# A change to a kernel

A Trainium2 kernel in raw Bass. Each change is traced through the code before it is run; then its result is given, and at the end why.

## The inputs

From the reference program:

~~~python
kernel_name = 'mk_gnn_preln_d4_gnn_r32_743ca8'
~~~

The reference program's inputs, by name, type and shape:

~~~text
x: float32 [625, 512]
src: int32 [20000]
dst: int32 [20000]
edge_type_10: int32 [20000]
edge_weight: float32 [20000]
node_vec1: float32 [625, 1]
L0_gnn_W1: float32 [512, 512]
L0_gnn_b1: float32 [512]
L0_gnn_W2: float32 [512, 512]
L0_gnn_b2: float32 [512]
L1_gnn_W1: float32 [512, 64]
L1_gnn_b1: float32 [64]
L1_gnn_W2: float32 [64, 512]
L1_gnn_b2: float32 [512]
L2_gnn_f_w1: float32 [64, 16]
L2_gnn_f_b1: float32 [16]
L2_gnn_f_w2: float32 [16, 16]
L2_gnn_f_b2: float32 [16]
L2_gnn_s1_w: float32 [4, 16, 512]
L2_gnn_s1_b: float32 [4, 512]
L2_gnn_b1_w: float32 [4, 16, 512]
L2_gnn_b1_b: float32 [4, 512]
L2_gnn_wq: float32 [4, 512, 512]
L2_gnn_bq: float32 [4, 512]
L2_gnn_wk: float32 [4, 512, 512]
L2_gnn_bk: float32 [4, 512]
L2_gnn_wv: float32 [4, 512, 512]
L2_gnn_bv: float32 [4, 512]
L2_gnn_wo: float32 [4, 512, 512]
L2_gnn_bo: float32 [4, 512]
L2_gnn_s2_w: float32 [4, 16, 512]
L2_gnn_s2_b: float32 [4, 512]
L2_gnn_b2_w: float32 [4, 16, 512]
L2_gnn_b2_b: float32 [4, 512]
L2_gnn_m_w1: float32 [4, 512, 512]
L2_gnn_m_b1: float32 [4, 512]
L2_gnn_m_w2: float32 [4, 512, 512]
L2_gnn_m_b2: float32 [4, 512]
L3_gnn_Wq: float32 [2, 512, 512]
L3_gnn_bq: float32 [2, 512]
L3_gnn_Wk: float32 [2, 512, 512]
L3_gnn_bk: float32 [2, 512]
L3_gnn_Wv: float32 [2, 512, 512]
L3_gnn_bv: float32 [2, 512]
L3_gnn_Ws: float32 [2, 512, 512]
L3_gnn_bs: float32 [2, 512]
L3_gnn_W1: float32 [512, 1024]
L3_gnn_b1: float32 [1024]
L3_gnn_W2: float32 [1024, 512]
L3_gnn_b2: float32 [512]
L3_gnn_ln_g: float32 [512]
L3_gnn_ln_b: float32 [512]
~~~

## The kernel

This version passes the check below. Parts that the changes do not touch are left out, as marked.

~~~python
from contextlib import ExitStack
import concourse.bass as bass
import numpy as np
from concourse import mybir
FP32, F32R = mybir.dt.float32, mybir.dt.float32r
BF16, FP16, I32 = mybir.dt.bfloat16, mybir.dt.float16, mybir.dt.int32
ALU = mybir.AluOpType
ACT = mybir.ActivationFunctionType
N, D, E = 625, 512, 20000
TILES, R = 5, 125
C = D // 128
H2 = 314
W = 2 * H2
# ... lines 14 to 25 left out
ET = E // R
CHUNKS = 5
CT = ET // CHUNKS
PACK = 4096.0
ROUND = 1.5 * 2 ** 23
class Jobs:
    def __init__(self, ring, names, times=1):
# ... lines 33 to 35 left out
        self.before = list(counts)
        self.uses = [sum(i % SLOTS == s for i in range(len(names))) for s in range(SLOTS)]
        counts[:] = [b + times * n for b, n in zip(counts, self.uses)]
    def count(self, name, it):
        s, k = self.at[name]
        return it * self.uses[s] + (self.before[s] + k)
    def wait_filled(self, eng, name, it=0):
        s = self.at[name][0]
        eng.wait_ge(self.filled[s], self.count(name, it) + 1)
        return s
    def wait_drained(self, eng, name, it=0):
        eng.wait_ge(self.drained[self.at[name][0]], self.count(name, it) + 1)
    def acquire(self, eng, name, it=0):
        n = self.count(name, it)
        if not isinstance(n, int) or n > 0:
            eng.wait_ge(self.drained[self.at[name][0]], n)
        return self.at[name][0]
class Steps:
    def __init__(self, sem, per_body=0):
        self.sem, self.per_body, self.n, self.it = sem, per_body, 0, 0
    def body(self, it):
        assert isinstance(it, int) and it == 0 or self.n in (0, self.per_body), (self.sem, self.n)
        self.it, self.n = it, 0
    def done(self, ins):
        ins.then_inc(self.sem, 1)
        self.n += 1
    def wait(self, eng):
        eng.wait_ge(self.sem, self.it * self.per_body + self.n)
# ... lines 64 to 83 left out
def build(nc, a, out):
    sizes = dict(res=10240, mask=12576, w0=16384, w1=16384, w2=16384, yt=20480, qk=20096, v=20480,
                 p=12576, pt=25120, ot=20096, ws=8192, cond=2528, rows=6144, small=4096)
# ... lines 87 to 91 left out
    def sb(name, region, shape, dtype=FP32, skip=0):
        return nc.alloc_sbuf_tensor_at(name, shape, dtype, offset=at[region] + skip, align_bytes=16)
# ... lines 94 to 103 left out
    def wide(s, p0=0, p1=128):
        return ps[s][p0:p1, :].rearrange("p (a b) -> p a b", a=2)[:, :, 0:H2]
# ... lines 106 to 134 left out
    vtmp = sb("vtmp", "ot", [R, 2, D])
# ... lines 136 to 142 left out
    pt = pair("pt", "pt", [R, TILES, W])
    ot = pair("ot", "ot", [128, C, W])
    rows = [sb(f"row{n}", "rows", [R, D], FP32, n * D * 4) for n in range(3)]
    cond = sb("cond", "cond", [128, W], F32R)
    ws_raw = sb("ws_raw", "ws", [128, 2, D])
    ws = sb("ws", "ws", [128, 2, D], F32R, 2 * D * 4)
    def sem(name):
        return nc.alloc_semaphore(name)
# ... lines 151 to 153 left out
    def own(eng):
        eng.sem_inc(s_own, 1)
# ... lines 156 to 165 left out
    def pe_wide(pe, jobs, name, it, lhs, rhs, count, m=128, ready=None, parts=(0, 1)):
        s = jobs.acquire(pe, name, it) if 0 in parts else jobs.at[name][0]
        for half in parts:
            ins = matmul3(pe, ps[s][0:m, 512 * half:512 * half + H2], lhs,
                          lambda j, kk: rhs(j, kk)[:, H2 * half:H2 * half + H2], count, None if half else ready)
        if 1 in parts:
            ins.then_inc(jobs.filled[s], 1)
    def pe_natural(pe, jobs, name, it, lhs, rhs, count, ready=None):
# ... lines 174 to 178 left out
            ins = pe.transpose(ps[s][0:rows_out, 128 * b:128 * b + rows_in], source(b),
                               ident[0:rows_in, 0:rows_in])
        ins.then_inc(jobs.filled[s], 1)
    def t_slice(t):
        return slice(t * R, (t + 1) * R)
    def proj(weights, act):
        return (lambda c: (lambda i, kk: weights[i][:, kk, c * 128:(c + 1) * 128])), (lambda j, kk: act[j][:, kk, :])
    def split_weights(pool, steps, slot, split_sem, pieces=range(C), cols=D):
        for kk in pieces:
            own(pool)
            steps.done(pool.tensor_scalar(w[slot][0][:, kk, 0:cols], w_raw[slot][:, kk, 0:cols], 1.0, 1.0,
                                          ALU.mult, ALU.mult))
            steps.wait(pool)
            pool.tensor_tensor(w[slot][1][:, kk, 0:cols], w_raw[slot][:, kk, 0:cols],
                               w[slot][0][:, kk, 0:cols].bitcast(FP32), ALU.subtract).then_inc(split_sem, 1)
    def dve_stats(dve, steps, t, source, stats_done):
        steps.done(dve.bn_stats(stats[:, t, :], source))
        steps.wait(dve)
        own(dve)
        dve.bn_aggr(mv[:, t, :], stats[:, t, :]).then_inc(stats_done, 1)
    def pool_rstd(pool, steps, t, rstd_done):
        own(pool)
        steps.done(pool.tensor_scalar(rstd[:, t:t + 1], mv[:, t, 1:2], EPS, 1.0, ALU.add, ALU.mult))
        steps.wait(pool)
        steps.done(pool.tensor_tensor(rstd[:, t:t + 1], rstd[:, t:t + 1], neg_half[:, :], ALU.pow))
        steps.wait(pool)
        own(pool)
        pool.tensor_scalar(nmr[:, t:t + 1], mv[:, t, 0:1], rstd[:, t:t + 1], -1.0, ALU.mult,
                           ALU.mult).then_inc(rstd_done, 1)
    def act_hi(act, jobs, name, it, out_ap, in_ap, hi_done, bias=0.0):
        jobs.wait_filled(act, name, it)
        act.activation(out_ap, in_ap, ACT.Identity, bias=bias).then_inc(hi_done, 1)
    def pe_scores(pe, jobs, h, t, it, qs, ks, r0, r1):
        pe_wide(pe, jobs, f"s{h}_{t}", it, lambda i, kk: qs[i][r0:r1, t_slice(t)], lambda j, kk: ks[j][r0:r1, :], 1, R)
    def pe_prob_transposes(pe, jobs, u, it, units, scaled):
        pe.wait_ge(scaled, it * units + u + 1)
        pe_transposes(pe, jobs, f"t{u // TILES}_{u % TILES}", it,
                      lambda b: prob[:, u % RING_P, b * R:(b + 1) * R], TILES, R, R)
    def pe_values(pe, jobs, h, c, it):
        for part, tile in ((0, 2), (1, TILES - 1)):
            jobs.wait_drained(pe, f"t{h}_{tile}", it)
            if part == 0:
                own(pe)
            pe_wide(pe, jobs, f"pv{h}", it, lambda i, kk: v[i][:, kk, c * 128:(c + 1) * 128],
                    lambda j, kk: pt[j][:, kk, :], TILES, parts=(part,))
    def dve_scores(dve, jobs, u, it, scale):
        name = f"s{u // TILES}_{u % TILES}"
        s = jobs.wait_filled(dve, name, it)
        o = u % SMALL_RING
        own(dve)
        dve.tensor_tensor_reduce(out=halves(prob[:, u % RING_P, :]), in0=wide(s, 0, R),
                                 in1=halves(mask[:, u % TILES, :]), scale=-scale, scalar=1e20, op0=ALU.add,
                                 op1=ALU.min, accum_out=low[:, o:o + 1]).then_inc(jobs.drained[s], 1)
    def act_exp(act, jobs, u, it, exp_done):
        jobs.wait_drained(act, f"s{u // TILES}_{u % TILES}", it)
        o = u % SMALL_RING
        act.activation(prob[:, u % RING_P, :], prob[:, u % RING_P, :], ACT.Exp, bias=low[:, o:o + 1], scale=-1.0,
                       accum_out=denom[:, o:o + 1]).then_inc(exp_done, 1)
    def dve_inverse(dve, steps, u, it, units, exp_done, rinv_done):
        dve.wait_ge(exp_done, it * units + u + 1)
        o = u % SMALL_RING
        steps.done(dve.tensor_scalar(rinv[:, o:o + 1], denom[:, o:o + 1], 1e-16, None, ALU.add))
        steps.wait(dve)
        dve.reciprocal(rinv[:, o:o + 1], rinv[:, o:o + 1]).then_inc(rinv_done, 1)
    def pool_scale(pool, u, it, units, rinv_done, scaled):
        pool.wait_ge(rinv_done, it * units + u + 1)
        o = u % SMALL_RING
        own(pool)
        pool.tensor_scalar(prob[:, u % RING_P, :], prob[:, u % RING_P, :], rinv[:, o:o + 1], 1.0, ALU.mult,
                           ALU.mult).then_inc(scaled, 1)
    def pt_view(part, t):
        return pt[part][:, :, t_slice(t)]
    cnt = sb("cnt", "p", [R, TILES, W])
    ids = [sb(n, "rows", [R, ET], I32, skip) for n, skip in (("dst_i", 0), ("src_i", 640))]
    dstf = sb("dstf", "rows", [R, ET], FP32, 1280)
    srcf = sb("srcf", "rows", [R, ET], FP32, 1920)
    srcm = sb("srcm", "rows", [R, ET], FP32, 2560)
    srcv = sb("srcv", "rows", [R, ET], FP32, 3200)
    upper = sb("upper", "rows", [R, ET], FP32, 3840)
    node = sb("node", "qk", [R, W], FP16)
# ... lines 259 to 275 stand in the diff
    s_ws0 = [sem(f"l0_w{n}_split") for n in range(3)]
    def column(dst, src):
        return dst, src
    with nc.Block() as block:
        @block.sync
        def _(sp):
            sp.dma_start(ids[0][:], a["dst"].rearrange("(p t) -> p t", t=ET)).then_inc(s_ids, 16)
            sp.dma_start(ids[1][:], a["src"].rearrange("(p t) -> p t", t=ET)).then_inc(s_ids, 16)
            sp.dma_start(x[:], a["x"].rearrange("(t p) f -> p t f", p=R)).then_inc(s_x, 16)
            for n, name in enumerate(("L0_gnn_W1", "L0_gnn_W2")):
                sp.dma_start(w_raw[n][:], a[name].rearrange("(c p) n -> p c n", p=128)).then_inc(s_wl[n], 16)
            with nc.allow_non_contiguous_dma("bias columns"):
                for dst, name, pat in ((b0c, "L0_gnn_b1", 1), (bq2, "L2_gnn_bq", 2), (bk2, "L2_gnn_bk", 2),
                                       (bm2, "L2_gnn_m_b1", 2), (bq3, "L3_gnn_bq", 2), (bk3, "L3_gnn_bk", 2),
                                       (bs3, "L3_gnn_bs", 2), (b1c3, "L3_gnn_b1", 1)):
                    src = a[name] if pat == 1 else a[name].rearrange("b n -> (b n)")
                    sp.dma_start(dst[:], src.rearrange("(c p) -> p c", p=128)).then_inc(s_small, 16)
            sp.wait_ge(s_small, 8 * 16)
        @block.gpsimd
        def _(pool):
            steps = Steps(s_pa)
            pool.iota(node[:], [[1, W]], base=0, channel_multiplier=0,
                      allow_small_or_imprecise_dtypes=True).then_inc(s_node, 1)
            steps.done(pool.memset(ident[:], 0.0))
            steps.done(pool.memset(cnt[:], 0.0))
            steps.wait(pool)
            steps.done(pool.affine_select(out=ident[:], in_=ident[:], compare_op=ALU.not_equal, fill=1.0, base=0,
                                          pattern=[[-1, 128]], channel_multiplier=1))
            steps.done(pool.memset(neg_half[:], -0.5))
            steps.wait(pool)
            for m in range(TILES):
                block_m = cnt[:, m, t_slice(m)]
                pool.tensor_tensor(block_m, block_m, ident[0:R, 0:R], ALU.add).then_inc(s_zero, 1)
# ... lines 309 to 329 stand in the diff
            dve.wait_ge(s_ids, 32)
            dve.tensor_copy(dstf[:], ids[0][:]).then_inc(s_idf, 1)
            steps.done(dve.tensor_copy(srcf[:], ids[1][:]))
            steps.wait(dve)
            steps.done(dve.tensor_scalar(upper[:], srcf[:], float(H2), None, ALU.is_ge))
            steps.wait(dve)
            dve.tensor_scalar(srcv[:], upper[:], PACK - 1, 1.0, ALU.mult, ALU.add).then_inc(s_idf, 1)
            dve.scalar_tensor_tensor(out=srcm[:], in0=upper[:], scalar=-float(H2), in1=srcf[:], op0=ALU.mult,
                                     op1=ALU.add).then_inc(s_idf, 1)
            dve.wait_ge(s_idf, 3)
            dve.wait_ge(s_node, 1)
            def onehots(tile, o, first):
                if not first:
                    dve.wait_ge(s_ohu, tile - OH + 1)
                dve.tensor_scalar(oh_d[:, o, :], node[:], dstf[:, bass.ds(tile, 1)], None,
# ... lines 345 to 374 stand in the diff
                    for t in range(TILES):
# ... lines 376 to 382 stand in the diff
            for t in range(TILES):
                act.wait_ge(s_rs, t + 1)
                act.activation(res[:, t, :], x[:, t, :], ACT.Relu, bias=nmr[:, t:t + 1],
# ... lines 386 to 391 stand in the diff
                pe.wait_ge(s_oh, 2 * tile + 2)
                for m in range(TILES):
                    ins = pe.matmul(bank((c * TILES + m) % 8), oh_d[:, o, t_slice(m)], oh_s[:, o, :], start=start,
                                    stop=stop)
                ins.then_inc(s_ohu, 1)
# ... lines 397 to 403 stand in the diff
                    for o in range(OH):
                        edge_tile(c, j * OH + (c * CT + o), o, False, False)
                for o in range(OH):
                    ins = edge_tile(c, c * CT + CT - OH + o, o, False, o == OH - 1)
                pe.wait_ge(s_ohu, (c + 1) * CT)
                pe.sem_inc(s_cf, 1)
    bi = pair("bi", "pt", [R, TILES, W])
    ai_hi = sb("ai_hi", "ot", [R, TILES, W], F32R)
    ai_lo = sb("ai_lo", "ot", [R, 3, W], F32R, TILES * W * 4)
    ai_lo2 = sb("ai_lo2", "v", [R, 2, W], F32R, TILES * D * 4)
    def ai(part, t):
        return ai_hi[:, t, :] if part == 0 else ai_lo[:, t, :] if t < 3 else ai_lo2[:, t - 3, :]
    agg = pair("agg", "qk", [128, C, W])
    ft = pair("ft", "yt", [128, C, W])
    rtmp = sb("rtmp", "rows", [128, 2, W])
    b2row = sb("b2row", "cond", [R, D])
    ht1 = pair("ht1", "qk", [128, C, W])
    r_sum = sb("r_sum", "pt", [R, TILES, HID], FP32, 8 * W * 4)
    r_nat = pair("r_nat", "yt", [R, TILES, 128])
    r_act = sb("r_act", "yt", [R, TILES, HID], FP32, 2 * TILES * 128 * 4)
    b1row = sb("b1row", "yt", [R, HID], FP32, 2 * TILES * 128 * 4 + TILES * HID * 4)
    gt = pair("gt", "rows", [128, W])
    MASKS_AFTER_G, MASKS_AFTER_F = ((0, 1), (2, 3), (4,), (5, 6)), ((7,), (8,), (9,), ())
    W2COL = 4 * HID
    w_l1 = [t[:].rearrange("p c n -> p (c n)") for t in (w_raw[2], w[2][0], w[2][1])]
    scratch = sb("scratch", "v", [R, W], FP32, TILES * D * 4 + 2 * W * 4)
    one_row = sb("one_row", "v", [1, D], FP32, TILES * D * 4 + 3 * W * 4)
    noise = sb("noise", "pt", [64, W])
    phase = sb("phase", "pt", [64, W], FP32, W * 4)
    turns = sb("turns", "pt", [64, W], I32, 2 * W * 4)
    angle = sb("angle", "pt", [64, W], FP32, 3 * W * 4)
    emb = sb("emb", "pt", [64, W], FP32, 4 * W * 4)
    pre = sb("pre", "pt", [COND, W], FP32, 5 * W * 4)
    sig = sb("sig", "pt", [COND, W], FP32, 6 * W * 4)
    cond_hi = sb("cond_hi", "pt", [128, W], F32R, 7 * W * 4)
    CONST = 8 * W * 4 + TILES * HID * 4
    act1 = sb("act1", "pt", [32, W], FP32, CONST)
    f_w1 = sb("f_w1", "pt", [64, COND], FP32, CONST + W * 4)
    f_w2 = sb("f_w2", "pt", [COND + 1, 128], FP32, CONST + W * 4 + 64)
    f_b1 = sb("f_b1", "pt", [COND, 1], FP32, CONST + W * 4 + 592)
    freq = sb("freq", "pt", [64, 1], FP32, CONST + W * 4 + 624)
    quarter = sb("quarter", "pt", [64, 1], FP32, CONST + W * 4 + 656)
    shift = sb("shift", "pt", [64, 1], FP32, CONST + W * 4 + 688)
    TWO_PI_HIGH = 6.28125
    TWO_PI_LOW = 2 * np.pi - TWO_PI_HIGH
    names = [f"b{t}" for t in range(TILES)] + [f"g{c}" for c in range(C)] + [f"f{c}" for c in range(C)]
    tail = ["o0", "o1", "c1", "o2", "o3", "y0", "o4", "y1", "r", "y2", "y3", "y4", "c2", "ga"]
    names += tail
    names += [f"p{t}" for t in range(TILES)]
    ring = ([sem(f"slot{s}_filled") for s in range(SLOTS)], [sem(f"slot{s}_drained") for s in range(SLOTS)], [0] * SLOTS)
    jobs = Jobs(ring, names)
    s_hi, s_ai, s_relu, s_fd = sem("g_hi"), sem("g_ai_split"), sem("g_relu"), sem("g_f_split")
    s_row, s_xb, s_st, s_rs, s_hn = sem("g_rows"), sem("g_bias_added"), sem("g_stats"), sem("g_rstd"), sem("g_norm")
    s_pg, s_vg, s_w2, s_r, s_pad, s_w2z = (sem("g_pool_steps"), sem("g_dve_steps"), sem("g_w2_split"),
                                           sem("g_r_split"), sem("g_pads"), sem("g_w2_zeroed"))
    s_r1 = sem("g_b1row")
    s_in, s_k, s_fw, s_sp = sem("c_loaded"), sem("c_constants"), sem("c_f_w2_ready"), sem("spilled")
    s_max, s_ln, s_m = sem("c_clamped"), sem("c_logs"), sem("c_masks")
    s_ang, s_sin, s_ex, s_a1 = sem("c_angle"), sem("c_sin"), sem("c_exp"), sem("c_act1")
    s_c2, s_xs, s_wszero, s_wsz = sem("c_cond_hi"), sem("x_spilled"), sem("ws_zeroed"), sem("ws_constant_rows")
    s_wsl, s_wss, s_rows = sem("ws_loaded"), sem("ws_split"), [sem(f"row{n}_loaded") for n in range(3)]
    s_wl2 = [sem(f"l2_w{n}_loaded") for n in range(3)]
    s_wsp = [sem(f"l2_w{n}_split") for n in range(3)]
    def block_of(name, it):
        ap = a[name][bass.ds(it, 1)] if not isinstance(it, int) else a[name][it:it + 1]
        return ap
    def load_w(sp, n, name, it, loaded):
        sp.dma_start(w_raw[n][:], block_of(name, it).rearrange("a (c p) n -> p (a c) n", p=128)).then_inc(loaded[n], 16)
    def load_ws(sp, which, it):
        for quad in range(4):
            for n, kind in enumerate("sb"):
                sp.dma_start(ws_raw[32 * quad:32 * quad + COND, n, :],
                             block_of(f"L2_gnn_{kind}{which}_w", it).rearrange("a c n -> (a c) n")).then_inc(s_wsl, 16)
                sp.dma_start(ws_raw[32 * quad + COND:32 * quad + COND + 1, n, :],
                             block_of(f"L2_gnn_{kind}{which}_b", it)).then_inc(s_wsl, 16)
    WS_DMAS = 16
    def split_ws(pool, steps):
        own(pool)
        steps.done(pool.tensor_scalar(ws[:], ws_raw[:], 1.0, 1.0, ALU.mult, ALU.mult))
        for n, quad in enumerate((1, 3)):
            steps.wait(pool)
            rows_q = slice(32 * quad, 32 * quad + 32)
            steps.done(pool.tensor_tensor(ws[rows_q], ws_raw[rows_q], ws[rows_q].bitcast(FP32), ALU.subtract))
        steps.wait(pool)
# ... lines 488 to 490 left out
    with nc.Block() as block:
        @block.sync
        def _(sp):
# ... lines 494 to 521 left out
            sp.dma_start(mask_spill, cnt[:]).then_inc(s_sp, 16)
# ... lines 523 to 529 left out
        def _(pool):
            steps = Steps(s_pg)
            steps.done(pool.memset(one_row[:], 1.0))
            steps.wait(pool)
# ... lines 534 to 538 left out
            for t in range(TILES):
                steps.done(pool.tensor_scalar(ai(0, t), cnt[:, t, :], 1.0, 1.0, ALU.mult, ALU.mult))
                steps.wait(pool)
                pool.tensor_tensor(ai(1, t), cnt[:, t, :], ai(0, t).bitcast(FP32),
                                   ALU.subtract).then_inc(s_ai, 1)
            pool.wait_ge(s_row, 16)
            for t in range(TILES):
                pool.tensor_tensor(x[:, t, :], x[:, t, :], b2row[:], ALU.add).then_inc(s_xb, 1)
            pool.wait_ge(s_wl[2], 48)
            steps.done(pool.tensor_scalar(w_l1[1][:, 0:W2COL + D], w_l1[0][:, 0:W2COL + D], 1.0, 1.0, ALU.mult,
                                          ALU.mult))
            steps.wait(pool)
# ... lines 551 to 559 left out
            for quad in range(2):
                part = slice(32 * quad, 32 * quad + 32)
                steps.done(pool.iota(freq[part, :], [[0, 1]], base=1, channel_multiplier=1,
                                     allow_small_or_imprecise_dtypes=True))
                steps.done(pool.memset(quarter[part, :], 0.25 * quad))
                steps.done(pool.memset(shift[part, :], float(np.pi / 2) * quad))
                steps.wait(pool)
            pool.memset(noise[:, N:W], 0.0).then_inc(s_k, 1)
            pool.tensor_scalar(freq[:], freq[:], float(np.float32(2 * np.pi / 16)), 1.0, ALU.mult,
                               ALU.mult).then_inc(s_k, 1)
# ... lines 570 to 581 left out
            for part in yt:
                steps.done(pool.memset(part[:, :, N:W].bitcast(FP32), 0.0))
# ... lines 584 to 588 left out
            for part in pt:
                steps.done(pool.memset(part[:, :, N:W].bitcast(FP32), 0.0))
            steps.wait(pool)
        @block.scalar
        def _(act):
# ... lines 594 to 597 left out
            for t in range(TILES):
                s = jobs.wait_filled(act, f"b{t}")
                act.activation(mask[:, t, 0:N].rearrange("p (a b) -> p a b", a=TILES), blocks(s, TILES, R),
                               ACT.Copy).then_inc(s_hn, 1)
                act.activation(bi[0][:, t, 0:N].rearrange("p (a b) -> p a b", a=TILES), blocks(s, TILES, R),
                               ACT.Copy).then_inc(s_hi, 1)
# ... lines 604 to 631 left out
            act.activation(halves(cond[0:64, :]), wide(s, 0, 64), ACT.Copy).then_inc(s_c2, 1)
            act.activation(halves(cond_hi[64:128, :]), wide(s, 64, 128), ACT.Copy).then_inc(s_c2, 1)
# ... lines 634 to 640 left out
        def _(dve):
# ... lines 642 to 649 left out
            def make_mask(n):
                counts, over, t = (mask, SCALE2, n) if n < TILES else (cnt, SCALE3, n - TILES)
# ... lines 652 to 656 left out
                steps.done(dve.tensor_tensor(diagonal, diagonal, ident[0:R, 0:R], ALU.subtract))
                steps.wait(dve)
# ... lines 659 to 662 left out
                steps.done(dve.tensor_scalar(counts[:, t, :], counts[:, t, :], 0.0, NOEDGE, ALU.is_equal, ALU.mult))
                steps.wait(dve)
                dve.wait_ge(s_ln, n + 1)
                dve.scalar_tensor_tensor(out=counts[:, t, :], in0=scratch[:], scalar=over, in1=counts[:, t, :],
                                         op0=ALU.mult, op1=ALU.add).then_inc(s_m, 1)
            def embed_noise():
                dve.wait_ge(s_in, 48)
                dve.wait_ge(s_k, 4)
                steps.done(dve.tensor_scalar(phase[:], noise[:], freq[:, 0:1], None, ALU.mult))
                steps.wait(dve)
                steps.done(dve.tensor_scalar(turns[:], phase[:], float(1 / (2 * np.pi)), quarter[:, 0:1], ALU.mult,
                                             ALU.add))
                steps.wait(dve)
                steps.done(dve.scalar_tensor_tensor(out=angle[:], in0=turns[:], scalar=-TWO_PI_HIGH, in1=phase[:],
                                                    op0=ALU.mult, op1=ALU.add))
                steps.wait(dve)
                steps.done(dve.scalar_tensor_tensor(out=phase[:], in0=turns[:], scalar=-TWO_PI_LOW, in1=angle[:],
                                                    op0=ALU.mult, op1=ALU.add))
                steps.wait(dve)
                steps.done(dve.tensor_scalar(angle[:], phase[:], shift[:, 0:1], 3.14159, ALU.add, ALU.min))
                steps.wait(dve)
                dve.tensor_scalar(phase[:], angle[:], -3.14159, None, ALU.max).then_inc(s_ang, 1)
            def act_one():
                dve.wait_ge(s_ex, 1)
                steps.done(dve.tensor_scalar(sig[:], sig[:], 1.0, None, ALU.add))
                steps.wait(dve)
                steps.done(dve.reciprocal(sig[:], sig[:]))
                steps.wait(dve)
                dve.tensor_tensor(act1[0:COND, :], pre[:], sig[:], ALU.mult).then_inc(s_a1, 1)
# ... lines 692 to 699 left out
            for c in range(C):
                jobs.wait_drained(dve, f"f{c}")
                steps.done(dve.tensor_copy(ft[0][:, c, :], rtmp[:, c % 2, :]))
                steps.wait(dve)
# ... lines 704 to 709 left out
            def residual(name, t):
                s = jobs.wait_filled(dve, name)
                dve.tensor_tensor(x[:, t, :], ps[s][0:R, 0:D], x[:, t, :], ALU.add).then_inc(jobs.drained[s], 1)
# ... lines 713 to 727 left out
            dve.tensor_tensor(r_sum[:], ps[s][0:R, 0:TILES * HID].rearrange("p (a b) -> p a b", a=TILES),
                              b1row[:].rearrange("p (a b) -> p a b", a=1).to_broadcast([R, TILES, HID]),
                              ALU.add).then_inc(jobs.drained[s], 1)
            jobs.wait_drained(dve, "r")
            steps.done(dve.tensor_scalar(r_act[:], r_sum[:], 0.0, None, ALU.max))
            steps.wait(dve)
            steps.done(dve.tensor_copy(r_nat[0][:, :, 0:HID], r_act[:]))
            steps.wait(dve)
# ... lines 736 to 740 left out
            dve.tensor_tensor(halves(cond[64:128, :]), wide(s, 64, 128), halves(cond_hi[64:128, :].bitcast(FP32)),
# ... lines 742 to 747 left out
        def _(pe):
            for t in range(TILES):
                pe_transposes(pe, jobs, f"b{t}", 0, lambda b: cnt[:, b, t_slice(t)], TILES, R, R)
# ... lines 751 to 758 left out
            def condition(name):
                s = jobs.acquire(pe, name)
                for half in range(2):
                    cols = slice(half * H2, half * H2 + H2)
                    if name == "c1":
                        ins = pe.matmul(ps[s][0:COND, 512 * half:512 * half + H2], f_w1[:], emb[:, cols], start=True,
                                        stop=True)
                    else:
                        ins = pe.matmul(ps[s][:, 512 * half:512 * half + H2], f_w2[:], act1[0:COND + 1, cols],
# ... lines 768 to 821 left out
    def body(eng, run, last_differs):
        n = BLOCKS - 1 if last_differs else BLOCKS
        with eng.Fori(0, n) as it:
# ... lines 825 to 827 left out
    with nc.Block() as block:
# ... lines 829 to 860 left out
        def _(pool):
            steps = Steps(s_pm, POOL_STEPS)
            def run(it, more):
                steps.body(it)
                def add_row(n, t):
                    pool.wait_ge(s_hn, it * 2 * TILES + TILES)
                    pool.wait_ge(s_rows[n], it * 16 + 16)
                    pool.tensor_tensor(res[:, t, :], res[:, t, :], rows[n][:], ALU.add).then_inc(s_xb, 1)
# ... lines 869 to 898 left out
        def modulate(dve, steps, it, name, t, norm_index):
# ... lines 900 to 903 left out
            steps.done(dve.tensor_tensor(y1[:], xn[:, t % 2, :], ps[s][0:R, 0:D], ALU.mult))
            steps.wait(dve)
            dve.tensor_tensor(y2[:, t % 2, :], y1[:], ps[s][0:R, D:2 * D], ALU.add).then_inc(jobs.drained[s], 1)
        @block.vector
        def _(dve):
# ... lines 909 to 912 left out
            def run(it, more):
# ... lines 914 to 924 left out
                for name in before_p:
# ... lines 926 to 935 left out
                    elif kind == "v":
# ... lines 937 to 941 left out
                        dve.tensor_tensor(vtmp[:, t % 2, :], ps[s][0:R, 0:D], rows[0][:], ALU.add).then_inc(jobs.drained[s], 1)
# ... lines 943 to 946 left out
                    elif kind in "qk":
# ... lines 948 to 950 left out
                        dve.scalar_tensor_tensor(out=halves(buf[h % 2][1][:]), in0=wide(s),
                                                 scalar=bias[:, bass.ds(it * C + h, 1)],
                                                 in1=halves(buf[h % 2][0][:]).bitcast(FP32), op0=ALU.add,
# ... lines 954 to 964 left out
                    elif kind == "p":
                        h = int(name[2])
                        s = wait_hi(name)
                        dve.tensor_tensor(halves(ot[1][:, h, :]), wide(s), halves(ot[0][:, h, :]).bitcast(FP32),
# ... lines 969 to 973 left out
                for c in range(C):
# ... lines 975 to 977 left out
                    for t in range(c, TILES, C):
                        dve.wait_ge(s_hn, it * 2 * TILES + 2 * TILES)
                        dve.wait_ge(s_rows[2], it * 16 + 16)
                        dve.tensor_tensor(res[:, t, :], res[:, t, :], rows[2][:], ALU.add).then_inc(s_xb2, 1)
                    jobs.wait_drained(dve, f"f{c}", it)
                    steps.done(dve.tensor_copy(ht[0][:, c, :], ftmp[:, c % 2, :]))
                    steps.wait(dve)
# ... lines 985 to 994 left out
            def residual(dve, steps, it, name, t):
                s = jobs.wait_filled(dve, name, it)
                dve.tensor_tensor(res[:, t, :], ps[s][0:R, 0:D], res[:, t, :], ALU.add).then_inc(jobs.drained[s], 1)
# ... lines 998 to 1001 left out
        def _(act):
            def run(it, more):
                for name in before_p:
# ... lines 1005 to 1016 left out
                    elif kind == "v":
# ... lines 1018 to 1020 left out
                        act.activation(v[0][:, t, :], vtmp[:, t % 2, :], ACT.Copy).then_inc(s_vh, 1)
# ... lines 1022 to 1029 left out
                    elif kind == "p":
                        act_hi(act, jobs, name, it, halves(ot[0][:, int(name[2]), :]), wide(s), s_hi)
                for c in range(C):
                    act.wait_ge(s_wl2[2], it * 32 + 32)
                    act.activation(w[2][0][:, c, :], w_raw[2][:, c, :], ACT.Copy).then_inc(s_w2h, 1)
# ... lines 1035 to 1041 left out
        def _(pe):
            def weights_ready(n, it, which):
                pe.wait_ge(s_wsp[n], it * 2 * C + which * C)
            def run(it, more):
                lhs_q, rhs_y = proj(w[1], yt)
                lhs_k, _ = proj(w[2], yt)
                for name in names:
                    kind = name[0]
                    if kind == "n":
# ... lines 1051 to 1053 left out
                        for n in range(2):
                            ins = pe.matmul(ps[s][0:R, D * n:D * n + D], cond[:, t_slice(t)], ws[:, n, :], start=True,
# ... lines 1056 to 1086 left out
                    elif kind == "o":
# ... lines 1088 to 1090 left out
                        pe_natural(pe, jobs, name, it, lambda i, kk: ot[i][:, kk, t_slice(t)],
# ... lines 1092 to 1113 left out
    enc = sb("enc", "ot", [128, C, W])
    acc = sb("acc", "ot", [128, C, W], FP32, C * W * 4)
# ... lines 1116 to 1124 left out
    with nc.Block() as block:
# ... lines 1126 to 1145 left out
        def _(dve):
            steps = Steps(s_ve_)
            dve.wait_ge(s_x, 16)
            for t in range(TILES):
                dve.tensor_tensor(x[:, t, :], x[:, t, :], res[:, t, :], ALU.add).then_inc(s_sum, 1)
# ... lines 1151 to 1158 left out
        def _(act):
# ... lines 1160 to 1163 left out
            for t in range(TILES):
                s = jobs.wait_filled(act, f"a{t}")
                act.activation(enc[:, :, t_slice(t)], blocks(s, C), ACT.Copy).then_inc(s_enc, 1)
                act.activation(yt[0][:, :, t_slice(t)], blocks(s, C), ACT.Copy).then_inc(s_hi, 1)
# ... lines 1168 to 1184 left out
    def layers(eng, run):
        with eng.Fori(0, LAYERS - 1) as it:
            run(it, True)
        run(LAYERS - 1, False)
    def layers_alike(eng, run):
        with eng.Fori(0, LAYERS) as it:
# ... lines 1191 to 1193 left out
    with nc.Block() as block:
# ... lines 1195 to 1239 left out
        def _(dve):
            steps = Steps(s_vt, UNITS3)
            dve.sem_inc(s_xt, 1)
            def run(it):
# ... lines 1244 to 1258 left out
                for name in names:
# ... lines 1260 to 1262 left out
                    if kind == "v":
# ... lines 1264 to 1268 left out
                        dve.tensor_tensor(xn[:, t % 2, :], ps[s][0:R, 0:D], rows[0][:], ALU.add).then_inc(jobs.drained[s], 1)
# ... lines 1270 to 1273 left out
                    elif kind in "qk":
# ... lines 1275 to 1277 left out
                        dve.scalar_tensor_tensor(out=halves(buf[c % 2][1][:]), in0=wide(s),
                                                 scalar=bias[:, bass.ds(it * C + c, 1)],
                                                 in1=halves(buf[c % 2][0][:]).bitcast(FP32), op0=ALU.add,
# ... lines 1281 to 1293 left out
                    else:
# ... lines 1295 to 1298 left out
                        before = into_acc[c][:into_acc[c].index(name)]
                        if before:
                            jobs.wait_drained(dve, before[-1], it)
                        if kind == "w":
                            dve.scalar_tensor_tensor(out=halves(acc[:, c, :]), in0=wide(s),
                                                     scalar=bs3[:, bass.ds(it * C + c, 1)], in1=halves(acc[:, c, :]),
                                                     op0=ALU.add, op1=ALU.add).then_inc(jobs.drained[s], 1)
                        else:
                            dve.tensor_tensor(halves(acc[p0:p1, c, :]), wide(s, p0, p1), halves(acc[p0:p1, c, :]),
                                              ALU.add).then_inc(jobs.drained[s], 1)
# ... lines 1309 to 1315 left out
        def _(act):
            def run(it):
                act.wait_ge(s_xt, it * C + 1)
                for c in range(C):
                    act.activation(acc[:, c, :], enc[:, c, :], ACT.Copy).then_inc(s_acc, 1)
                for name in names:
                    kind = name[0]
                    s = jobs.at[name][0]
                    if kind == "v":
                        t = int(name[1])
                        jobs.wait_drained(act, name, it)
                        act.activation(v[0][:, t, :], xn[:, t % 2, :], ACT.Copy).then_inc(s_vh, 1)
# ... lines 1328 to 1335 left out
                for c in range(C):
# ... lines 1337 to 1339 left out
                    act.activation(yt[0][:, c, :], acc[:, c, :], ACT.Copy).then_inc(s_xh, 1)
# ... lines 1341 to 1377 left out
    z = sb("z", "pt", [R, TILES, D])
    nrm = sb("nrm", "pt", [R, TILES, D], FP32, TILES * D * 4)
# ... lines 1380 to 1395 left out
    with nc.Block() as block:
# ... lines 1397 to 1409 left out
        def _(pool):
# ... lines 1411 to 1416 left out
            for t in range(TILES):
                pool.tensor_tensor(xo[:, t, :], xo[:, t, :], res[:, t, :], ALU.add).then_inc(s_xs, 1)
                jobs.wait_filled(pool, f"a{t}")
                pool.tensor_tensor(nrm[:, t, :], nrm[:, t, :], rows[0][:], ALU.add).then_inc(s_nb, 1)
# ... lines 1421 to 1426 left out
        def _(dve):
            steps = Steps(s_vd_)
            def affine(t, n, out_ap):
# ... lines 1430 to 1432 left out
                steps.done(dve.tensor_tensor(y1[:], xn[:, t % 2, :], rows[1][:], ALU.mult))
                steps.wait(dve)
                dve.tensor_tensor(out_ap, y1[:], rows[2][:], ALU.add).then_inc(s_n, 1)
# ... lines 1436 to 1445 left out
            for c in range(2 * C):
                jobs.wait_drained(dve, f"f{c}")
                steps.done(dve.tensor_copy(ut[0][:, c, :], ftmp[:, c % 2, :]))
                steps.wait(dve)
# ... lines 1450 to 1452 left out
            def result(t):
                affine(t, 1, y2[:, t % 2, :])
                dve.wait_ge(s_n, TILES + t + 1)
                dve.tensor_tensor(xo[:, t, :], y2[:, t % 2, :], xo[:, t, :], ALU.add).then_inc(s_o, 1)
            for t in range(TILES):
                s = jobs.wait_filled(dve, f"p{t}")
                dve.tensor_tensor(z[:, t, :], ps[s][0:R, 0:D], nrm[:, t, :], ALU.add).then_inc(jobs.drained[s], 1)
# ... lines 1460 to 1469 left out
        def _(act):
            for t in range(TILES):
                s = jobs.wait_filled(act, f"n{t}")
                act.activation(z[:, t, :], ps[s][0:R, 0:D], ACT.Copy).then_inc(jobs.drained[s], 1)
# ... lines 1474 to 1538 left out
~~~

## The check

Each version is built for the chip and then run in the instruction-level simulator with its race detector on. The run must end, and the outputs must be finite and agree with the reference within bounds. A version can fail by a data race, a semaphore race, a deadlock, NaN or inf, wrong values, a read of memory that it has not written, or a refusal by the build. The simulator fills memory that was never written with NaN and refuses most reads of bytes that still belong to an earlier tile.

## Change 1, to the kernel above

~~~diff
--- before.py
+++ after.py
@@ -259,17 +259,28 @@
     OH = 4
     oh_d = sb("oh_d", "qk", [R, OH, W], BF16, 1280)
     oh_s = sb("oh_s", "qk", [R, OH, H2], BF16, 1280 + OH * W * 2)
-    above = sb("above", "ws", [R, 2, H2])
-    below = sb("below", "ws", [R, 2, H2], FP32, 2 * H2 * 4)
-    quotient = sb("quotient", "cond", [R, H2])
+    HALF = TILES * H2 * 4 + 8
+    words = sb("words", "pt", [R, TILES, H2])
+    quotient = sb("quotient", "pt", [R, TILES, H2], FP32, HALF)
+    above = sb("above", "ot", [R, TILES, H2])
+    below = sb("below", "ot", [R, TILES, H2], FP32, HALF)
     h_pair = pair("h", "yt", [R, TILES, D])
+    def unpack_above(eng, c, m):
+        n = c * TILES + m
+        eng.wait_ge(s_words, n + 1)
+        if c > 0:
+            eng.wait_ge(s_added, 2 * (n - TILES) + 2)
+        eng.tensor_scalar(quotient[:, m, :], words[:, m, :], -2001.0, 1 / PACK, ALU.add, ALU.mult).then_inc(s_quot, 1)
+        eng.wait_ge(s_quot, n + 1)
+        eng.tensor_scalar(above[:, m, :], quotient[:, m, :], ROUND, -ROUND, ALU.add, ALU.add).then_inc(s_above, 1)
     def bank(n, cols=H2):
         return ps[n // 2][0:R, 512 * (n % 2):512 * (n % 2) + cols]
     s_ids, s_x, s_node, s_idf = sem("ids_loaded"), sem("x_loaded"), sem("node_made"), sem("ids_ready")
     s_wl = [sem(f"w{n}_loaded") for n in range(3)]
     s_small = sem("columns_loaded")
     s_oh, s_ohu = sem("onehots_ready"), sem("onehots_used")
-    s_cf, s_unp = sem("counts_filled"), sem("counts_unpacked")
+    s_cf, s_words = sem("counts_filled"), sem("counts_moved")
+    s_quot, s_above, s_below = sem("quotients"), sem("counts_above"), sem("counts_below")
     s_added, s_zero = sem("counts_added"), sem("counts_set")
     s_st, s_rs, s_hn, s_hh, s_hl = sem("a_stats"), sem("a_rstd"), sem("a_norm"), sem("a_hhi"), sem("a_hlo")
     s_pa, s_va = sem("a_pool_steps"), sem("a_dve_steps")
@@ -309,21 +320,26 @@
             def add(c):
                 for m in range(TILES):
                     n = c * TILES + m
-                    pool.wait_ge(s_unp, 2 * n + 2)
-                    pool.wait_ge(s_zero if n < TILES else s_added, TILES if n < TILES else 2 * (n - TILES) + 2)
-                    pool.tensor_tensor(cnt[:, m, 0:H2], cnt[:, m, 0:H2], below[:, n % 2, :],
-                                       ALU.add).then_inc(s_added, 1)
-                    pool.tensor_tensor(cnt[:, m, H2:W], cnt[:, m, H2:W], above[:, n % 2, :],
-                                       ALU.add).then_inc(s_added, 1)
+                    before = (s_zero, TILES) if c == 0 else (s_added, 2 * (n - TILES) + 2)
+                    pool.wait_ge(*before)
+                    pool.wait_ge(s_above, n + 1)
+                    if c < CHUNKS - 1:
+                        pool.wait_ge(s_below, n + 1)
+                        pool.tensor_tensor(cnt[:, m, 0:H2], cnt[:, m, 0:H2], below[:, m, :],
+                                           ALU.add).then_inc(s_added, 1)
+                    pool.tensor_tensor(cnt[:, m, H2:W], cnt[:, m, H2:W], above[:, m, :],
+                                       ALU.add).then_inc(s_added if c < CHUNKS - 1 else s_zero, 1)
             for t in range(TILES):
                 pool.wait_ge(s_st, t + 1)
                 pool_rstd(pool, steps, t, s_rs)
             for c in range(CHUNKS):
+                if c < CHUNKS - 1:
+                    for m in range(TILES):
+                        unpack_above(pool, c, m)
                 add(c)
                 if c < 2:
                     pool.wait_ge(s_wl[c], 16)
                     split_weights(pool, steps, c, s_ws0[c])
-            pool.wait_ge(s_added, 2 * CHUNKS * TILES)
         @block.vector
         def _(dve):
             steps = Steps(s_va)
@@ -345,30 +361,28 @@
                                   ALU.is_equal).then_inc(s_oh, 1)
                 dve.tensor_scalar(oh_s[:, o, :], node[:, 0:H2], srcm[:, bass.ds(tile, 1)],
                                   srcv[:, bass.ds(tile, 1)], ALU.is_equal, ALU.mult).then_inc(s_oh, 1)
-            def unpack(c):
-                for m in range(TILES):
+            def unpack_below(c, tiles):
+                for m in tiles:
                     n = c * TILES + m
-                    b = n % 8
-                    dve.wait_ge(s_cf, c + 1)
-                    if n >= 2:
-                        dve.wait_ge(s_added, 2 * (n - 2) + 2)
-                    steps.done(dve.tensor_scalar(quotient[:], bank(b), -2001.0, 1 / PACK, ALU.add, ALU.mult))
-                    steps.wait(dve)
-                    dve.tensor_scalar(above[:, n % 2, :], quotient[:], ROUND, -ROUND, ALU.add,
-                                      ALU.add).then_inc(s_unp, 1)
-                    dve.wait_ge(s_unp, 2 * n + 1)
-                    dve.scalar_tensor_tensor(out=below[:, n % 2, :], in0=above[:, n % 2, :], scalar=-PACK,
-                                             in1=bank(b), op0=ALU.mult, op1=ALU.add).then_inc(s_unp, 1)
+                    dve.wait_ge(s_above, n + 1)
+                    if c > 0:
+                        dve.wait_ge(s_added, 2 * (n - TILES) + 2)
+                    dve.scalar_tensor_tensor(out=below[:, m, :], in0=above[:, m, :], scalar=-PACK,
+                                             in1=words[:, m, :], op0=ALU.mult, op1=ALU.add).then_inc(s_below, 1)
             for c in range(CHUNKS):
                 for o in range(OH):
                     onehots(c * CT + o, o, c == 0)
-                if c > 0:
-                    unpack(c - 1)
-                else:
+                if c == 0:
                     dve.wait_ge(s_x, 16)
                     for t in range(TILES):
                         dve_stats(dve, steps, t, x[:, t, :], s_st)
-                with dve.Fori(1, CT // OH) as j:
+                else:
+                    unpack_below(c - 1, (0, 1))
+                for o in range(OH):
+                    onehots(c * CT + OH + o, o, False)
+                if c > 0:
+                    unpack_below(c - 1, (2, 3, 4))
+                with dve.Fori(2, CT // OH) as j:
                     for o in range(OH):
                         onehots(j * OH + (c * CT + o), o, False)
                 if c == 1:
@@ -376,7 +390,11 @@
                         dve.wait_ge(s_hh, t + 1)
                         dve.tensor_tensor(h_pair[1][:, t, :], res[:, t, :], h_pair[0][:, t, :].bitcast(FP32),
                                           ALU.subtract).then_inc(s_hl, 1)
-            unpack(CHUNKS - 1)
+            for m in range(TILES):
+                unpack_above(dve, CHUNKS - 1, m)
+                unpack_below(CHUNKS - 1, (m,))
+                dve.wait_ge(s_below, (CHUNKS - 1) * TILES + m + 1)
+                dve.tensor_tensor(cnt[:, m, 0:H2], cnt[:, m, 0:H2], below[:, m, :], ALU.add).then_inc(s_added, 1)
         @block.scalar
         def _(act):
             act.wait_ge(s_x, 16)
@@ -386,6 +404,13 @@
                                scale=rstd[:, t:t + 1]).then_inc(s_hn, 1)
                 act.wait_ge(s_hn, t + 1)
                 act.activation(h_pair[0][:, t, :], res[:, t, :], ACT.Copy).then_inc(s_hh, 1)
+            for c in range(CHUNKS):
+                act.wait_ge(s_cf, c + 1)
+                for m in range(TILES):
+                    n = c * TILES + m
+                    if c > 0:
+                        act.wait_ge(s_below, n - TILES + 1)
+                    act.activation(words[:, m, :], bank(n % 8), ACT.Copy).then_inc(s_words, 1)
         @block.tensor
         def _(pe):
             def edge_tile(c, tile, o, start, stop):
@@ -397,7 +422,7 @@
                 return ins
             for c in range(CHUNKS):
                 if c > 0:
-                    pe.wait_ge(s_unp, 2 * min(c * TILES, max(0, (c + 1) * TILES - 8)))
+                    pe.wait_ge(s_words, (c + 1) * TILES - 8)
                 for o in range(OH):
                     edge_tile(c, c * CT + o, o, o == 0, False)
                 with pe.Fori(1, CT // OH - 1) as j:
~~~

### Trace

1. The hunks, in order.
 - Buffers: `above`, `below` move from "ws" to "ot" as [R,5,314]. `words` and `quotient` go in "pt" with HALF = 6288. `unpack_above` is new.
 - Semaphores: `s_unp` goes; `s_words`, `s_quot`, `s_above`, `s_below` arrive.
 - Pool `add(c)`: the last chunk does only the H2:W half and increments `s_zero`. Pool runs `unpack_above` for chunks 0 to 3. The final `pool.wait_ge(s_added, 50)` goes.
 - DVE: `unpack_below` is split into tiles (0,1) and (2,3,4) around a second group of one-hots; the loop starts at 2. A DVE tail does chunk 4 and increments `s_added`.
 - ACT: copies PSUM banks to `words`, incrementing `s_words`.
 - PE: waits `s_words >= (c+1)*5-8`.

2. Space. One tile group is 5*314*4 = 6280 bytes. `quotient` starts at 6288 and ends at 12568, inside pt = 25120. `below` also ends at 12568, inside ot = 20096. The 1280-byte node buffer and the one-hots in "qk" are untouched. `words` is written by ACT before any reader, `quotient` and `above` by `unpack_above`, `below` by `unpack_below`, all under those names. Pool now reads only SBUF; ACT and PE touch PSUM. All are legal by the Trainium skill's PSUM page. This closes.

3. Does PE reuse a bank too early? Chunk c uses n = 5c..5c+4 with bank n%8. The last predecessor is n-8 = 5c-4, so `s_words` must be 5c-3. The wait gives 2, 7, 12, 17 for c = 1..4, which is exactly 5c-3. At c=1, banks 5, 6, 7, 0, 1 are used, and words 0 and 1 have been copied. ACT may still read banks 2, 3, 4, which are different banks. It closes on that wait.

4. Does the pipeline stall? CT = 160/5 = 32 and CT//OH = 8. One-hots cover tiles 0-3, 4-7, and 8-31 by `Fori(2, 8)`. At c=2 the second group needs PE to run, which needs words 7. ACT for n=6 waits `s_below >= 2`, given by chunk 0. At c=3 words 12 needs n=11, hence `s_below >= 7`, which arrives with `unpack_below(1, (0, 1))` during c=2. At c=4 words 17 needs n=16, hence `s_below >= 12`, given during c=3. Pool `add(0)` waits `s_below` 1..5 from DVE in c=1, and those need only `s_above` from Pool, which Pool issues before `add(0)`. There is no cycle.

5. Reuse of the SBUF groups, middle trip n=7. ACT overwrites words[2] after `s_below >= 3`. That below op read words, and followed `s_above >= 3`, which followed the quotient that read words. Pool overwrites above[2] after `s_added >= 6`, which is the second add of n=2. While only Pool increments `s_added`, the count names its op exactly. DVE's write of below[2] has the same wait. This closes for chunks 0 to 3.

6. `s_above` and `s_quot` in the tail: the incrementing engine changes from Pool to DVE at n=20. DVE waited `s_above >= 20` in `unpack_below(3, ...)`, so all 20 Pool increments of both have landed. These handovers are ordered. `s_zero` also gets five late increments, but by Pool after its own wait for 5 in chunk 0.

7. `s_added` in the tail: is the handover ordered there too? Pool makes 2 per tile for n = 0..19, total 40. DVE adds 5. The tail for m=0, n=20:
 - `eng.wait_ge(s_words, n + 1)`: 21, from ACT, which needs `s_cf` 5 and `s_below` 16.
 - `eng.wait_ge(s_added, 2 * (n - TILES) + 2)`: 32.
 - quotient, above, below, then the cnt add with `.then_inc(s_added, 1)`.
 Nothing here requires Pool's increments 33..40. Those belong to `add(3)` for n = 16..19, gated by `s_below` only. Up to m=0's `cnt` add, no PE, ACT or DVE wait on the chunk-4 path concerns Pool beyond that 32.

8. With numbers. Pool stands at 32 and DVE finishes m=0: the value is 33. DVE m=1 waits 34; one Pool increment (33rd, the below add of n=16) completes it, although Pool's above add of n=16 has not finished. DVE then rewrites above[:, 1, :] while Pool may still read it. For m=2 the wait is 36: two DVE increments plus 34 from Pool satisfy it, with neither add for n=17 done, so below[2], above[2] and cnt[:, 2, 0:H2] are all exposed. The wait can thus be met by different sets of increments.

9. Does any other line rescue this? `unpack_below(4, (m,))` repeats the same `s_added` threshold, no stronger. `s_below >= 21` is DVE's own. Pool's `add(4)` waits 32, 34, ... are in the same mixed count, and DVE never waits for Pool's chunk-4 work. On a usual timing Pool finishes chunk 3 long before the tail, since 24 one-hot tiles pass in between, so values may come out right; but time is no ordering.

10. The removed `pool.wait_ge(s_added, 2 * CHUNKS * TILES)`: no printed line in this block now waits for the last DVE adds or the `s_zero` adds. The next block's PE begins with transposes of `cnt` and no printed wait. Whether the block's end covers completion is not shown, so this remains a later, secondary doubt.

11. Weighing: banks, space and progress close. The semaphore count shared by Pool and DVE in chunk 4 is unordered in the program itself, and is met before the block ends. The data overlap needs an unusual schedule, while the ambiguous wait at 34 is present in the structure on every schedule. The forecast is a semaphore race on `s_added`.

Verdict before the run: it fails with a semaphore race (chance of passing: 10 in 100).

### Result

The version failed with a semaphore race.

~~~text
SemaphoreRace: DVE (I-998) increments semaphore 116:counts_added from 40 to 41 and is not ordered after Pool (I-431)'s wait for it >= 34, which can be met by Pool (I-410) (incremented it to 33), Pool (I-411) (incremented it to 34) and also by Pool (I-410) (incremented it to 33) and this update: on hardware the wait may pass after either.
~~~

## Trying a fix

Step 7 found it: DVE's `cnt` add is the update 40 to 41, ordered only behind count 32. The wait for 34 is Pool's for n = 21 in `add(4)`; I-410 and I-411 are likely Pool's adds for n = 16. `s_added` must count Pool's adds alone.

~~~diff
--- before.py
+++ after.py
@@ -341,4 +341,5 @@
                     pool.wait_ge(s_wl[c], 16)
                     split_weights(pool, steps, c, s_ws0[c])
+            pool.wait_ge(s_zero, 3 * TILES)
         @block.vector
         def _(dve):
@@ -395,5 +396,5 @@
                 unpack_below(CHUNKS - 1, (m,))
                 dve.wait_ge(s_below, (CHUNKS - 1) * TILES + m + 1)
-                dve.tensor_tensor(cnt[:, m, 0:H2], cnt[:, m, 0:H2], below[:, m, :], ALU.add).then_inc(s_added, 1)
+                dve.tensor_tensor(cnt[:, m, 0:H2], cnt[:, m, 0:H2], below[:, m, :], ALU.add).then_inc(s_zero, 1)
         @block.scalar
         def _(act):
~~~

`s_added` now ends at 40 with Pool as its only source, so 32 to 40 name exact adds. `s_zero` takes DVE's five after Pool's early waits for 5, since DVE first waits for 32. Its total is 5 + 5 + 5 = 15, all required by Pool's new final wait, which also covers step 10's doubt about the next block. A hidden fault elsewhere remains the risk. Chance of passing: 86 in 100.

The patched version passed the check.

The run confirms that keeping DVE's tail adds off `s_added` removes the race; the patched version was not run on a chip. The patch cures the fault and keeps the split tail. The final `pool.wait_ge(s_zero, 3 * TILES)` was not tested alone, so its need is unproven; it gives up part of the change, the removal of Pool's closing wait. By the code, a new semaphore for both late adds should also do.

## Why change 1 failed

A wait may be met by one set of increments only. An increment that it does not count, and that could stand in for one it counts, has to be ordered after the wait or after the increments it counts. The message applies this rule, and DVE's first tail add met neither condition.

Before the change, all increments of `s_added` came from Pool, in program order, so each threshold named one of its adds.

On a chip, the same mixed count also lets DVE's waits pass and overwrite `above[:, 1, :]` while Pool still reads it. That would be real damage, but Pool would have to lag far behind. In this run its count was already 40, so harm is possible and not run.

The trace in hindsight. The forecast was right. Steps 7 and 8 decided it. Step 8 worked through DVE's own waits, while the message names Pool's wait, which step 9 mentions as "in the same mixed count".

Step 2 is false in "1280-byte node buffer": `node` takes 628*2 = 1256 bytes, and 1280 is the offset of `oh_d`. Step 7 is false in "gated by `s_below` only": `add(3)` also waits on `s_added` through `before` and on `s_above`.

Step 10 rested partly on left-out lines. The patched version adds a closing wait of its own, so its pass does not settle whether that doubt was justified.

To carry over. When part of a chunked accumulation moves to a second engine, check whether its increments land on a semaphore whose thresholds were counted for one engine. Then check whether the second engine's first increment is ordered after each remaining wait, the first engine's own waits included, or after every increment that the wait counts.
